# A change to a kernel

A Trainium2 kernel in raw Bass. Each change is traced through the code before it is run; then its result is given, and at the end why.

## The inputs

The reference program's inputs, by name, type and shape:

~~~text
x: float32 [32, 128, 128]
ctx_1024: float32 [32, 128, 128]
mask_BxS2_if1: int32 [32, 128]
mask_BxS2_ik1: int32 [32, 128]
L0_xattn_W0: float32 [128, 128]
L0_xattn_W1: float32 [128, 128]
L0_ffn_router_w: float32 [8, 128]
L0_ffn_w1: float32 [8, 512, 128]
L0_ffn_b1: float32 [8, 512]
L0_ffn_w2: float32 [8, 128, 512]
L0_ffn_b2: float32 [8, 128]
L1_xattn_Wq: float32 [128, 128]
L1_xattn_bq: float32 [128]
L1_xattn_Wk: float32 [128, 128]
L1_xattn_bk: float32 [128]
L1_xattn_Wv: float32 [128, 128]
L1_xattn_bv: float32 [128]
L1_xattn_Wp: float32 [128, 128]
L1_xattn_bp: float32 [128]
L1_ffn_router_w: float32 [8, 128]
L1_ffn_router_b: float32 [8]
L1_ffn_W: float32 [8, 128, 256]
L1_ffn_V: float32 [8, 128, 256]
L1_ffn_W_out: float32 [8, 256, 128]
L2_xattn_ln1_w: float32 [128]
L2_xattn_ln1_b: float32 [128]
L2_xattn_ln2_w: float32 [128]
L2_xattn_ln2_b: float32 [128]
L2_xattn_Wq: float32 [128, 1024]
L2_xattn_Wkv: float32 [128, 2048]
L2_xattn_Wo: float32 [1024, 128]
L2_ffn_gate_w: float32 [128, 8]
L2_ffn_gate_up_w: float32 [8, 128, 512]
L2_ffn_down_w: float32 [8, 256, 128]
L3_xattn_Wq_w: float32 [128, 128]
L3_xattn_Wq_b: float32 [128]
L3_xattn_Wk_w: float32 [128, 128]
L3_xattn_Wk_b: float32 [128]
L3_ffn_gate_w: float32 [128, 8]
L3_ffn_w1: float32 [8, 128, 512]
L3_ffn_b1: float32 [8, 512]
L3_ffn_w2: float32 [8, 512, 128]
L3_ffn_b2: float32 [8, 128]
~~~

## The kernel

This version passes the check below. Parts that the changes do not touch are left out, as marked.

~~~python
from contextlib import ExitStack
import concourse.bass as bass
from concourse import mybir
import numpy as np
ALU = mybir.AluOpType
ACT = mybir.ActivationFunctionType
AX = mybir.AxisListType
F32 = mybir.dt.float32
BF16 = mybir.dt.bfloat16
I32 = mybir.dt.int32
U32 = mybir.dt.uint32
F32R = mybir.dt.float32r
P = 128
B = 32
G = 4
NG = B // G
E = 8
# ... lines 18 to 20 left out
MASKED = -1e30
# ... lines 22 to 24 left out
TILES_TOP2 = (2 * B * P + E * (P - 1)) // P + 1
TILES_TOP1 = (B * P + E * (P - 1)) // P + 1
TILES_CAP = E * CAPACITY // P
BIAS_PARTS = [("L0_ffn_b1", E * H1), ("L3_ffn_b1", E * H1), ("L0_ffn_b2", E * P), ("L3_ffn_b2", E * P),
              ("L1_xattn_bq", P), ("L1_xattn_bk", P), ("L1_xattn_bv", P), ("L1_xattn_bp", P)]
BIAS_AT = {}
_at = 0
for _n, _w in BIAS_PARTS:
    BIAS_AT[_n] = (_at, _w)
    _at += _w
BIAS_WIDTH = _at
ROUTER_B_AT = BIAS_WIDTH
BIAS_TOTAL = BIAS_WIDTH + P
class Steps:
    def __init__(self, counter, names):
        self.base, self.names = counter.value, names
        self.counter, self.seen = counter, 0
# ... lines 42 to 49 left out
        self.counter.value = self.base + turns * len(self.names)
class Chain:
    def __init__(self, eng):
        self.eng = eng
    def link(self, ins=None):
        self.eng.drain()
class Counter:
    def __init__(self, sem):
        self.sem, self.value = sem, 0
# ... lines 59 to 69 left out
def build(nc, A, out):
    with ExitStack() as top:
        names = set()
        def sb_in(ctx, name, shape, dt=F32):
            while name in names:
                name += "_"
            names.add(name)
            return ctx.enter_context(nc.sbuf_tensor(name, shape, dt))
        def sb(name, shape, dt=F32):
            return sb_in(top, name, shape, dt)
        def counter(name):
            return Counter(top.enter_context(nc.semaphore(name)))
        ps = top.enter_context(nc.psum_tensor("psum_banks", [P, 8, 512], F32))
        bank = [ps[:, i, :] for i in range(8)]
        X = sb("x_rows", [P, B, P])
        XN = sb("normed_rows", [P, B, P])
        Y1 = sb("gathered_rows", [P, B, P])
        CT = sb("ctx_rows", [P, B, P])
        CTT = sb("ctx_turned", [P, B, P])
        SETA1 = sb("expert_w1_a", [P, E * H1])
        SETA2 = sb("expert_w2_a", [P, E * H1])
        SETB = sb("expert_w_b", [P, 2 * E * H1])
        SETB1, SETB2 = SETB[:, 0:E * H1], SETB[:, E * H1:2 * E * H1]
        ident = sb("ident", [P, P])
        tri = sb("tri", [P, P], BF16)
        ones = sb("ones", [P, P], BF16)
        iota8 = sb("iota8", [P, E])
        blocks = sb("head_blocks", [P, P + 16])
        wsmall = sb("wsmall", [P, 8, P])
        router = sb("router", [P, 4, E])
        rows3 = sb("bias_rows", [3, 2 * E * P + 4 * P + P], BF16)
        cols = sb("bias_cols", [P, 6])
# ... lines 102 to 107 left out
        tile_expert = sb("tile_expert", [1, TILES_TOP2], I32)
        iota_tile = sb("iota_tile", [P, TILES_TOP2])
        iota_slot = sb("iota_slot", [P, P])
        row_number = sb("row_number", [P, B])
        mask = sb("mask_row", [1, B * P], BF16)
        xn = nc.dram_tensor("normed_rows_dram", [B * P, P], F32).ap()
        ys = nc.dram_tensor("expert_rows", [TILES_TOP2 * P, P], F32).ap()
# ... lines 115 to 124 stand in the diff
        act_done = counter("act_done")
        dve_done = counter("dve_done")
        pool_done = counter("pool_done")
        bias_stored = counter("bias_stored")
        rows_loaded = counter("rows_loaded")
# ... lines 130 to 149 left out
        weights_b = counter("weights_b")
        weights_x = counter("weights_x")
        y_turned = counter("y_turned")
        y_hi = counter("y_hi")
        y_kept = counter("y_kept")
        y_added = counter("y_added")
        def group(t, g):
# ... lines 157 to 284 stand in the diff
        def norm_scales(ch, dve, var, rstd, work):
            half, sq = work[:, 0, :], work[:, 1, :]
            bits = work[:, 2, :].bitcast(I32)
            ch.link(dve.tensor_scalar(sq, var, EPS, None, ALU.add))
            dve.tensor_scalar(half, sq, -0.5, None, ALU.mult)
            ch.link(dve.tensor_scalar(bits, sq.bitcast(I32), 1, None, ALU.logical_shift_right))
            ch.link(dve.tensor_scalar(rstd.bitcast(I32), bits, -1.0, RSQRT_SEED, ALU.mult, ALU.add))
            for _ in range(3):
# ... lines 293 to 300 stand in the diff
            for j in range(W * G):
                dve.bn_aggr(st["mv"][:, j, :], st["stats"][:, j, :])
            ch.link()
            norm_scales(ch, dve, st["mv"][:, :, 1], st["rstd"][:, :], st["work"])
            for w in range(W):
                if free:
                    free(w)
# ... lines 308 to 316 left out
        def close_streams(SS, ctx=False):
# ... lines 318 to 340 left out
        def tail_norms(dve, ch, i, SS, st, T, free=None):
            norm_all(dve, ch, st, lambda w: x_tile(i * W + w), lambda w: tile_in(T[w]["tl"]["rows"]),
                     lambda w, ins: ins.then_inc(SS[w].dve.sem, SS[w].DVE.tick("tail_normed")), free)
        def tail_dve(dve, ch, g, i, S, tl, logits_bank):
# ... lines 345 to 354 left out
            dve.tensor_copy(flat(group(IX, g)), flat(tl["ix"][:, :, :])).then_inc(S.dve.sem, S.DVE.tick("logits_kept"))
# ... lines 356 to 372 left out
        def tail_act(act, g, i, S, tl, turn_bank):
            act.wait_ge(S.pe.sem, S.PE.at(i, "turn_tail"))
            act.copy(flat(tl["turned"][:, :, :]), turn_bank[:, :]).then_inc(S.act.sem, S.ACT.tick("tail_turned"))
            yield
            act.copy(flat(group(XN, g)), flat(tl["rows"][:, :, :])).then_inc(S.act.sem, S.ACT.tick("tail_kept"))
            yield
        def turn_before(steps, i):
            return i * len(steps.names) + steps.base
        def streams(pe=(), act=(), dve=(), pool=(), tail=True):
            t = TAIL if tail else {}
            return [Stream(c, list(pe) + t.get("pe", []), list(act) + t.get("act", []), list(dve) + t.get("dve", []),
                           list(pool) + t.get("pool", [])) for c in stream_counters]
        def carve(big, at, shape):
            n = int(np.prod(shape[1:]))
            v = big[:, at:at + n]
            return v.rearrange("p (a b) -> p a b", b=shape[2]) if len(shape) == 3 else v
        def turn_group(pe, bank_, src):
# ... lines 390 to 396 stand in the diff
                             act=["ctx_turned", "keys_kept"] + [f"{n}{h}" for h in range(2) for n in ("u_turned", "exp", "p_turned")],
                             dve=["u_normed", "max0", "u_new", "max1"], pool=["x_and_u"])
                T = []
                for w in range(W):
                    t = {"keys": carve(SETA1, w * 2 * G * P, [P, 2, G * P]), "cg": carve(SETA2, w * 2 * G * P, [P, G, P]),
                         "probsT": carve(SETA2, (2 * w + 1) * G * P, [P, G, P]), "u": sb_in(ph, "u_rows", [P, G, P]),
                         "uT": sb_in(ph, "u_turned", [P, G, P]), "probs": sb_in(ph, "probs", [P, G, P]),
                         "xu": sb_in(ph, "x_plus_u", [P, G, P]),
                         "sums": sb_in(ph, "sums", [P, 2, G]), "nmax": sb_in(ph, "neg_max", [P, 2, G]), "rinv": sb_in(ph, "rinv", [P, 2, G]),
                         "A": bank[2 * w], "B": bank[2 * w + 1]}
# ... lines 407 to 416 stand in the diff
                        if more:
                            pool.wait_ge(S.pe.sem, S.PE.at(i, "turn_ctx"))
                            copy_ctx(w, i + 1, S, t)
                        yield
# ... lines 421 to 429 stand in the diff
                @block.tensor
                def _(pe):
                    def body(w, i, S, t):
                        g, A_, B_ = i * W + w, t["A"], t["B"]
                        pe.wait_ge(S.dve.sem, turn_before(S.DVE, i))
# ... lines 435 to 443 left out
                        for h in range(2):
# ... lines 445 to 456 left out
                            pe.wait_ge(S.act.sem, S.ACT.at(i, f"p_turned{h}"))
                            for j in range(G):
                                ins = pe.matmul(A_[:, j * P:(j + 1) * P], t["probsT"][:, j, :], flat(CT[:, bass.ds(g * G + j, 1), :]), start=True, stop=True)
# ... lines 460 to 466 stand in the diff
                def _(act):
                    def body(w, i, S, t):
                        g, A_, B_ = i * W + w, t["A"], t["B"]
                        act.wait_ge(S.pe.sem, S.PE.at(i, "turn_ctx"))
                        act.copy(flat(group(CTT, g)), A_[:, :]).then_inc(S.act.sem, S.ACT.tick("ctx_turned"))
# ... lines 472 to 474 left out
                        act.copy(t["keys"][:, 1, :], A_[:, :]).then_inc(S.act.sem, S.ACT.tick("keys_kept"))
                        yield
                        for h in range(2):
                            act.wait_ge(S.pe.sem, S.PE.at(i, f"turn_u{h}"))
                            act.copy(flat(t["uT"][:, :, :]), B_[:, :]).then_inc(S.act.sem, S.ACT.tick(f"u_turned{h}"))
# ... lines 480 to 486 left out
                            act.copy(flat(t["probsT"]), B_[:, :]).then_inc(S.act.sem, S.ACT.tick(f"p_turned{h}"))
# ... lines 488 to 492 left out
                def _(dve):
                    ch = Chain(dve)
                    def body(w, i, S, t):
                        g, A_ = i * W + w, t["A"]
                        for h in range(2):
                            dve.wait_ge(S.pe.sem, S.PE.at(i, f"scores{h}"))
                            dve.tensor_reduce(t["nmax"][:, h, :], A_[:, :].rearrange("p (j l) -> p j l", j=G), AX.X, ALU.max, negate=True).then_inc(S.dve.sem, S.DVE.tick(f"max{h}"))
# ... lines 500 to 506 left out
                            for j in range(G):
                                dst, add = (t["u"][:, j, :], t["u"][:, j, :]) if h == 0 else (x_tile(g)(j), t["xu"][:, j, :])
                                ins = dve.scalar_tensor_tensor(dst, A_[:, j * P:(j + 1) * P], t["rinv"][:, h, j:j + 1], add, ALU.mult, ALU.add)
                            if h == 0:
# ... lines 511 to 521 stand in the diff
                close_streams(SS, ctx=True)
        attention_0()
        EIGHT = 8
        def route(layer, top, capacity):
            n_tiles = {0: TILES_TOP2, 1: TILES_CAP, 2: TILES_TOP2, 3: TILES_TOP1}[layer]
            with ExitStack() as ph:
# ... lines 528 to 552 left out
                def _(sp):
                    sp.dma_start(xn.rearrange("(t p) d -> p t d", p=P), XN[:, :, :]).then_inc(rows_stored.sem, 16)
                    sp.wait_ge(rows_stored.sem, rows_stored.value + 16)
# ... lines 556 to 562 left out
                def _(pool):
                    def eight(i, s, first):
                        pool.wait_ge(tiles_marked.sem, i + (marked0 + 1))
                        pool.tensor_tensor(hot_tile[:, s, :, :], hot_tile[:, s, :, :].bitcast(F32),
                                           pair_row[:, :, :].rearrange("p b k -> p (b k)")[:, bass.ds(i * EIGHT, EIGHT)].unsqueeze(2).to_broadcast([P, EIGHT, n_tiles]),
                                           ALU.mult).then_inc(pairs_made.sem, 1)
                    eights(pool, eight)
                dv, pv, av = dve_done.value, pe_done.value, act_done.value
                @block.vector
                def _(dve):
# ... lines 573 to 585 left out
                    if top == 2:
                        dve.tensor_tensor(ohb[:, :, :], oh[:, 0, :, :], oh[:, 1, :, :], ALU.add).then_inc(dve_done.sem, 1)
                        dve.tensor_tensor(expo[:, :, 0], MX[:, :, 1], MX[:, :, 0], ALU.subtract).then_inc(dve_done.sem, 1)
                    else:
                        dve.tensor_copy(ohb[:, :, :], oh[:, 0, :, :]).then_inc(dve_done.sem, 1)
                        dve.tensor_tensor(expo[:, :, :], LG[:, :, :], MX[:, :, 0:1].to_broadcast([P, B, E]), ALU.subtract).then_inc(dve_done.sem, 1)
                    dve.wait_ge(pe_done.sem, pv + 1)
# ... lines 593 to 627 left out
                    ch.link(dve.scalar_tensor_tensor(slot_row[:, :], slot_tile[:, :], -float(P), slots, ALU.mult, ALU.add))
                    eights(dve, eight)
                    if not capacity:
                        ch.link(dve.tensor_tensor(tcmp[:, 0:n_tiles, :], iota_tile[0:1, 0:n_tiles].unsqueeze(2).to_broadcast([1, n_tiles, E]),
# ... lines 632 to 638 stand in the diff
                    if top == 2:
                        ch.link(dve.tensor_scalar(tmp[:, :, 0], expo[:, :, 1], 1.0, None, ALU.add))
                        ch.link(dve.reciprocal(WT[:, 0, :], tmp[:, :, 0]))
                        ch.link(dve.tensor_tensor(WT[:, 1, :], WT[:, 0, :], expo[:, :, 1], ALU.mult))
                        if capacity:
                            dve.tensor_tensor(WT[:, :, :], WT[:, :, :], keep[:, :, :], ALU.mult)
# ... lines 645 to 648 left out
                def _(act):
                    act.wait_ge(dve_done.sem, dv + 2)
                    if top == 2:
                        act.activation(expo[:, :, 1], expo[:, :, 0], ACT.Exp).then_inc(act_done.sem, 1)
# ... lines 653 to 662 stand in the diff
                    pe.matmul(bank[0][:, 0:B * E], tri[:, :], ohb[:, :, :].rearrange("p b e -> p (b e)"), start=True, stop=True)
# ... lines 664 to 678 stand in the diff
                            ins = pe.matmul(bank[7][:, 0:n_tiles], hot_row[:, s, r, :], hot_tile[:, s, r, :], start=first and s == 0 and r == 0, stop=True, skip_group_check=True)
                        ins.then_inc(pairs_summed.sem, 1)
# ... lines 681 to 688 stand in the diff
        def experts(layer):
            n_tiles = {0: TILES_TOP2, 1: TILES_CAP, 2: TILES_TOP2, 3: TILES_TOP1}[layer]
            W1, W2 = (SETA1, SETA2) if layer in (0, 2) else (SETB1, SETB2)
            gated = layer in (1, 2)
            NC = 2 if gated else 4
            UNROLL = 4
            with ExitStack() as ph:
# ... lines 696 to 719 left out
                def _(sp):
                    if not gated:
                        at, width = BIAS_AT[f"L{layer}_ffn_b1"]
                        sp.dma_start(b1[:, :], bias_dram[:, at:at + width]).then_inc(rows_loaded.sem, 16)
                    if layer in (0, 2):
                        load_expert_weights(sp, layer + 1)
                @block.gpsimd
                def _(pool):
                    for j in range(n_tiles):
                        if j >= 4:
                            pool.wait_ge(rows_turned.sem, j + (rows_turned.value - 3))
                        pool.indirect_dma_start(xr[:, j % 4, :], None, xn, bass.IndirectOffsetOnAxis(ap=SOURCE[:, j:j + 1], axis=0)).then_inc(sorted_in[j % 4].sem, 16)
                @block.tensor
                def _(pe):
                    if not gated:
                        pe.wait_ge(rows_loaded.sem, b1_here)
# ... lines 736 to 738 left out
                    def turn_rows(j, u):
                        if exists(j):
# ... lines 741 to 744 left out
                            pe.transpose(bank[u % 2][:, 0:P], xr[:, u, :], ident[:, :]).then_inc(rows_turned.sem, 1)
# ... lines 746 to 817 left out
                def _(dve):
                    def step(k, u):
# ... lines 820 to 824 left out
                        if gated and exists(j):
                            dve.wait_ge(gates_kept.sem, j + (gates_kept.value + 1))
                            half = 0 if layer == 1 else 256
                            dve.tensor_tensor(hid[:, s, :], bank[2 + s][:, half:half + 256], gat[:, s, :], ALU.mult).then_inc(hidden_kept.sem, 1)
# ... lines 829 to 851 left out
        def gather_group(pool, g, top):
            for t in range(g * G, (g + 1) * G):
                for k in range(top):
                    dst = (XN, Y1)[k]
                    pool.indirect_dma_start(dst[:, t, :], None, ys, bass.IndirectOffsetOnAxis(ap=POS[:, k, t:t + 1], axis=0)).then_inc(gathered[g % 2].sem, 16)
# ... lines 857 to 863 left out
        def load_expert_weights(sp, layer):
# ... lines 865 to 877 left out
            for dst, src in srcs:
                sp.dma_start(dst, src).then_inc(done.sem, 16)
            done.value += 16 * len(srcs)
        def combine_and_store(top):
            with nc.Block() as block:
                @block.gpsimd
                def _(pool):
                    gather_turns(pool, top)
                @block.vector
                def _(dve):
                    ch = Chain(dve)
                    with dve.Fori(0, NG) as g:
                        dve.wait_ge(rows_here.sem, g + (rows_here.value + 1))
                        combine(dve, ch, g, top)
                        dve.sem_inc(combined.sem, 1)
                @block.sync
                def _(sp):
                    with sp.Fori(0, NG) as g:
                        sp.wait_ge(combined.sem, g + 1)
                        sp.dma_start(out[bass.ds(g * G, G), :, :].rearrange("t p d -> p t d"), group(X, g)).then_inc(stored.sem, 16)
                    sp.wait_ge(stored.sem, 16 * NG)
# ... lines 899 to 907 left out
        def attention_1(top_before):
            with ExitStack() as ph:
# ... lines 910 to 924 left out
                st = norm_tiles(ph)
                block = ph.enter_context(nc.Block())
                @block.gpsimd
                def _(pool):
                    def copy_ctx(i):
                        for w in range(W):
                            if i:
                                pool.wait_ge(SS[w].pe.sem, SS[w].PE.at(i - 1, "v"))
                            pool.tensor_copy(flat(T[w]["ctx"]), flat(group(CTT, i * W + w))).then_inc(ctx_copied[w].sem, 1)
                    gather_turns(pool, top_before, copy_ctx)
                @block.vector
                def _(dve):
# ... lines 937 to 941 left out
                    def soft_heads(i, S, t, src, name, at):
                        dst, red = t[name], t["red"]
                        dve.wait_ge(S.pe.sem, S.PE.at(i, name))
                        ch.link(dve.tensor_reduce(red[:, at, :], heads(src), AX.X, ALU.max))
                        dve.tensor_tensor(heads(dst), heads(src), wide(red[:, at, :]), ALU.subtract).then_inc(S.dve.sem, S.DVE.tick(f"{name}_less"))
# ... lines 947 to 950 left out
                        dve.tensor_tensor(heads(dst), heads(dst), wide(red[:, at + 1, :]), ALU.mult).then_inc(S.dve.sem, S.DVE.tick(f"{name}_soft"))
                        yield
                    def body(w, i, S, t):
# ... lines 954 to 957 left out
                        dve.tensor_tensor(t["kvm"][:, :, P:VX], B_[:, 0:G].unsqueeze(2).to_broadcast([P, G, 16]),
                                          blocks[:, P:VX].unsqueeze(1).to_broadcast([P, G, 16]), ALU.mult).then_inc(S.dve.sem, S.DVE.tick("kv_masked"))
# ... lines 960 to 970 left out
                    with dve.Fori(0, TURNS) as i:
                        weave(soft_heads(i, SS[w], T[w], T[w]["A"][:, :], "k", 0) for w in range(W))
                        combine_turn(dve, ch, i, top_before)
                        norm_all(dve, ch, st, lambda w: x_tile(i * W + w), lambda w: tile_in(T[w]["u"]),
                                 lambda w, ins: ins.then_inc(SS[w].dve.sem, SS[w].DVE.tick("u_normed")),
                                 lambda w: dve.wait_ge(SS[w].act.sem, turn_before(SS[w].ACT, i)))
# ... lines 977 to 981 left out
                def _(act):
                    def body(w, i, S, t):
                        g, A_, B_ = i * W + w, t["A"], t["B"]
                        def keep(step, name, dst):
                            act.wait_ge(S.pe.sem, S.PE.at(i, step))
                            act.copy(flat(t[dst][:, :, :]), B_[:, :]).then_inc(S.act.sem, S.ACT.tick(name))
# ... lines 988 to 1006 left out
                def _(pe):
# ... lines 1008 to 1014 left out
                    def body(w, i, S, t):
                        g, A_, B_ = i * W + w, t["A"], t["B"]
                        pe.wait_ge(S.dve.sem, turn_before(S.DVE, i))
                        pe.wait_ge(ctx_copied[w].sem, i + (ctx_copied[w].value + 1))
                        biased(A_, 1, t["ctx"], wsmall[:, 3, :]).then_inc(S.pe.sem, S.PE.tick("k"))
                        biased(B_, 2, t["ctx"], wsmall[:, 4, :]).then_inc(S.pe.sem, S.PE.tick("v"))
# ... lines 1021 to 1026 left out
                        biased(A_, 0, t["uT"], wsmall[:, 2, :]).then_inc(S.pe.sem, S.PE.tick("q"))
# ... lines 1028 to 1048 left out
                        biased(A_, 3, t["uT"], wsmall[:, 5, :]).then_inc(S.pe.sem, S.PE.tick("proj"))
# ... lines 1050 to 1058 left out
        def attention_2_norms(top_before):
            with ExitStack() as ph:
# ... lines 1061 to 1063 left out
                st = norm_tiles(ph)
                block = ph.enter_context(nc.Block())
                @block.sync
                def _(sp):
                    load_expert_weights(sp, 2)
                @block.gpsimd
                def _(pool):
                    gather_turns(pool, top_before)
                @block.vector
                def _(dve):
# ... lines 1074 to 1076 left out
                    def signal(name):
# ... lines 1078 to 1087 left out
                def _(pe):
                    def body(w, i, S, t):
                        for src, b_, step, normed in (("c", t["A"], "turn_c", "c"), ("u", t["B"], "turn_l", "l")):
                            pe.wait_ge(S.dve.sem, S.DVE.at(i, normed))
                            pe.wait_ge(S.act.sem, turn_before(S.ACT, i))
                            turn_group(pe, b_, tile_in(t[src])).then_inc(S.pe.sem, S.PE.tick(step))
                            yield
                    with pe.Fori(0, TURNS) as i:
                        weave(body(w, i, SS[w], T[w]) for w in range(W))
                @block.scalar
                def _(act):
                    def body(w, i, S, t):
                        for b_, dst, step, kept, at in ((t["A"], 0, "turn_c", "c_kept", 2), (t["B"], P, "turn_l", "l_kept", 4)):
                            act.wait_ge(S.pe.sem, S.PE.at(i, step))
                            act.activation(KVT[:, bass.ds((i * W + w) * G, G), dst:dst + P], b_[:, :].rearrange("p (j d) -> p j d", d=P), ACT.Identity, scale=cols[:, at:at + 1],
                                           bias=cols[:, at + 1:at + 2]).then_inc(S.act.sem, S.ACT.tick(kept))
                            yield
                    with act.Fori(0, TURNS) as i:
                        weave(body(w, i, SS[w], T[w]) for w in range(W))
                close_streams(SS)
                close_gathers(top_before)
        def attention_2():
            with ExitStack() as ph:
                wqk = carve(SETA2, 2048, [P, HEADS, P])
                wvo = carve(flat(Y1[:, :, :]), 2048, [P, HEADS, P])
                raw = {"q_k_v": flat(Y1[:, 0:24, :]), "o": flat(XN[:, 24:32, :])}
# ... lines 1114 to 1124 left out
                with nc.Block() as block:
                    p0, a0 = pe_done.value, act_done.value
                    @block.sync
                    def _(sp):
                        sp.dma_start(raw["q_k_v"][:, 0:INNER], A["L2_xattn_Wq"]).then_inc(weights_x.sem, 16)
                        sp.dma_start(raw["q_k_v"][:, INNER:3 * INNER], A["L2_xattn_Wkv"]).then_inc(weights_x.sem, 16)
                        sp.dma_start(raw["o"].rearrange("p (c d) -> p c d", d=P), A["L2_xattn_Wo"].rearrange("(c p) d -> p c d", p=P)).then_inc(weights_x.sem, 16)
# ... lines 1132 to 1149 left out
                    def _(act):
                        for k in range(6):
                            act.wait_ge(pe_done.sem, p0 + k + 1)
                            act.copy(turned[:, k * 512:(k + 1) * 512], bank[k][:, :]).then_inc(act_done.sem, 1)
                        for k in range(8):
                            act.wait_ge(pe_done.sem, p0 + 6 + k + 1)
                            dst = (wqk if k < 4 else wvo)[:, :, :].rearrange("p (q i r) d -> p q i r d", q=2, r=2)[:, k % 4 // 2, :, k % 2, :]
                            src = bank[k][:, :].rearrange("p (i d) -> p i d", d=P)
                            ins = act.mul(dst, src, float(HD) ** -0.5) if k < 4 else act.copy(dst, src)
                        ins.then_inc(act_done.sem, 1)
# ... lines 1160 to 1174 left out
                def signal(eng, S, sem, name, ins):
# ... lines 1176 to 1191 left out
                def _(pool):
                    def copy(b, s):
                        y = flat(KVT[:, bass.ds(b, 1), :])
                        pool.tensor_copy(yparts[:, 2 * s, :], y)
                        pool.tensor_copy(flat(ycopy[:, :, :]), y)
                        pool.drain()
                        pool.tensor_tensor(yparts[:, 2 * s + 1, :], y, yparts[:, 2 * s, :].bitcast(F32), ALU.subtract).then_inc(pool_done.sem, 1)
                    copy(0, 0)
                    pool.wait_ge(y_turned.sem, y_turned.value + 1)
                    copy(1, 1)
                    with pool.Fori(1, B // 2) as i:
                        for s in range(2):
                            pool.wait_ge(y_turned.sem, i * 2 + (s + y_turned.value))
                            copy(i * 2 + s, s)
# ... lines 1206 to 1320 left out
                def _(pe):
                    pe.wait_ge(act_done.sem, act_done.value)
                    all_steps(pe_step)(pe)
                @block.scalar
                def _(act):
                    all_steps(act_step)(act)
                @block.vector
                def _(dve):
                    all_steps(dve_step)(dve)
                    add_rows(dve, B, LAST + 1)
# ... lines 1331 to 1334 left out
        def tail_only(layer):
            with ExitStack() as ph:
                SS = streams()
                T = [{"tl": tail_tiles(ph, sb_in(ph, "tail_rows", [P, G, P]), sb_in(ph, "tail_turned", [P, G, P]))} for w in range(W)]
                st = norm_tiles(ph)
                block = ph.enter_context(nc.Block())
                @block.vector
                def _(dve):
                    ch = Chain(dve)
                    with dve.Fori(0, TURNS) as i:
                        tail_norms(dve, ch, i, SS, st, T, lambda w: dve.wait_ge(SS[w].act.sem, turn_before(SS[w].ACT, i)))
                        weave(tail_dve(dve, ch, i * W + w, i, SS[w], T[w]["tl"], bank[2 * w]) for w in range(W))
                @block.tensor
                def _(pe):
                    with pe.Fori(0, TURNS) as i:
                        weave(tail_pe(pe, i, SS[w], T[w]["tl"], layer, bank[2 * w + 1], bank[2 * w]) for w in range(W))
                @block.scalar
                def _(act):
                    with act.Fori(0, TURNS) as i:
                        weave(tail_act(act, i * W + w, i, SS[w], T[w]["tl"], bank[2 * w + 1]) for w in range(W))
                close_streams(SS)
        def attention_3(top_before):
            SCALE = float(P) ** -0.5
            with ExitStack() as ph:
# ... lines 1359 to 1369 left out
                st = norm_tiles(ph)
# ... lines 1371 to 1373 left out
                def _(sp):
                    sp.dma_start(mask[:, :], mask_dram[1:2, :]).then_inc(masks_loaded.sem, 16)
                @block.gpsimd
                def _(pool):
                    gather_turns(pool, top_before)
# ... lines 1379 to 1491 left out
~~~

## The check

Each version is built for the chip and then run in the instruction-level simulator with its race detector on. The run must end, and the outputs must be finite and agree with the reference within bounds. A version can fail by a data race, a semaphore race, a deadlock, NaN or inf, wrong values, a read of memory that it has not written, or a refusal by the build. The simulator fills memory that was never written with NaN and refuses most reads of bytes that still belong to an earlier tile.

## Change 1, to the kernel above

~~~diff
--- before.py
+++ after.py
@@ -115,10 +115,16 @@
         bias_dram = nc.dram_tensor("bias_split", [3, BIAS_TOTAL], BF16).ap()
         mask_dram = nc.dram_tensor("mask_rows", [2, B * P], BF16).ap()
         loaded = counter("loaded")
-        x_loaded = counter("x_loaded")
-        ctx_loaded = counter("ctx_loaded")
         masks_loaded = counter("masks_loaded")
         W = 4
+        TURNS = NG // W
+        x_loaded = [counter(f"x_loaded{w}") for w in range(W)]
+        ctx_loaded = [counter(f"ctx_loaded{w}") for w in range(W)]
+        first_weights = counter("first_weights")
+        mask_words = counter("mask_words")
+        mask_made = counter("mask_made")
+        bias_split_made = counter("bias_split_made")
+        masks_split_made = counter("masks_split_made")
         stream_counters = [[counter(f"{n}{w}") for n in ("pe_step", "act_step", "dve_step", "pool_step")] for w in range(W)]
         ctx_copied = [counter(f"ctx_copied{w}") for w in range(W)]
         pe_done = counter("pe_done")
@@ -157,128 +163,109 @@
             return t[:, bass.ds(g * G, G), :]
         def flat(ap):
             return ap.rearrange("p a d -> p (a d)")
+        wraw = Y1[:, 0:6, :]
+        NBC = BIAS_TOTAL // P
+        braw = sb("bias_raw", [P, NBC])
+        mask_i = flat(XN[0:1, :, :]).bitcast(I32)
+        def group_rows(name, i, w):
+            at = (i * W + w) * G
+            return A[name][at:at + G].rearrange("t p d -> p t d")
         with ExitStack() as ph:
-            wraw = sb_in(ph, "small_raw", [P, 6, P])
-            rraw = sb_in(ph, "router_raw", [E, 2, P])
-            NBC = BIAS_TOTAL // P
-            braw = sb_in(ph, "bias_raw", [P, NBC])
-            bres = sb_in(ph, "bias_rest", [P, 2, NBC])
-            bsp = sb_in(ph, "bias_split_sb", [P, 3, NBC], BF16)
-            mraw = sb_in(ph, "mask_raw", [P, 2, B], I32)
-            mbf = sb_in(ph, "mask_bf", [P, 2, B], BF16)
             block = ph.enter_context(nc.Block())
-            n_loads = 0
             @block.sync
             def _(sp):
-                nonlocal n_loads
-                def load(dst, src):
-                    nonlocal n_loads
-                    sp.dma_start(dst, src).then_inc(loaded.sem, 16)
-                    n_loads += 1
-                sp.wait_ge(dve_done.sem, 1)
-                for name, width in BIAS_PARTS:
-                    at = BIAS_AT[name][0] // P
-                    src = A[name] if len(A[name].shape) == 1 else A[name].rearrange("e f -> (e f)")
-                    load(braw[:, at:at + width // P], src.rearrange("(p c) -> p c", p=P))
-                load(braw[0:E, NBC - 1:NBC], A["L1_ffn_router_b"].rearrange("(e a) -> e a", a=1))
-                for m, name in enumerate(("mask_BxS2_if1", "mask_BxS2_ik1")):
-                    load(mraw[:, m, :], A[name].rearrange("b (q c) -> (b q) c", c=B))
-                for i, name in enumerate(("L1_xattn_Wq", "L1_xattn_Wk", "L1_xattn_Wv", "L1_xattn_Wp",
-                                          "L3_xattn_Wq_w", "L3_xattn_Wk_w")):
-                    load(wraw[:, i, :], A[name])
-                load(wsmall[:, 0, :], A["L0_xattn_W0"])
-                load(wsmall[:, 1, :], A["L0_xattn_W1"])
-                load(rraw[:, 0, :], A["L0_ffn_router_w"])
-                load(rraw[:, 1, :], A["L1_ffn_router_w"])
-                load(router[:, 2, :], A["L2_ffn_gate_w"])
-                load(router[:, 3, :], A["L3_ffn_gate_w"])
-                for i, name in enumerate(("L3_xattn_Wq_b", "L3_xattn_Wk_b", "L2_xattn_ln1_w", "L2_xattn_ln1_b",
-                                          "L2_xattn_ln2_w", "L2_xattn_ln2_b")):
-                    load(cols[:, i:i + 1], A[name].rearrange("(p a) -> p a", a=1))
-                sp.wait_ge(dve_done.sem, 4)
-                for k in range(3):
-                    for name, width in BIAS_PARTS + [("router_b", P)]:
-                        at = BIAS_AT.get(name, (ROUTER_B_AT,))[0]
-                        sp.dma_start(bias_dram[k, at:at + width].rearrange("(p c) -> p c", p=P),
-                                     bsp[:, k, at // P:(at + width) // P]).then_inc(bias_stored.sem, 16)
-                for m in range(2):
-                    sp.dma_start(mask_dram[m, :].rearrange("(p c) -> p c", p=P), mbf[:, m, :]).then_inc(bias_stored.sem, 16)
-                sp.wait_ge(bias_stored.sem, 16 * (3 * (len(BIAS_PARTS) + 1) + 2))
-                sp.dma_start(mask[:, :], mask_dram[0:1, :]).then_inc(masks_loaded.sem, 16)
-                at = BIAS_AT["L0_ffn_b2"][0]
-                sp.dma_start(rows3[:, :], bias_dram[:, at:at + 2 * E * P + 5 * P]).then_inc(rows_loaded.sem, 16)
-                sp.dma_start(SETB1[:, :].rearrange("p (c h) -> p c h", h=P), A["L0_ffn_w1"].rearrange("e (c p) h -> p (e c) h", p=P)).then_inc(weights_b.sem, 16)
-                sp.dma_start(SETB2[:, :].rearrange("p (e f) -> p e f", e=E), A["L0_ffn_w2"].rearrange("e h f -> h e f")).then_inc(weights_b.sem, 16)
+                for w in range(W):
+                    sp.dma_start(group(X, w), group_rows("x", 0, w)).then_inc(x_loaded[w].sem, 16)
+                sp.dma_start(mask_i, A["mask_BxS2_if1"].rearrange("(a b) s -> a (b s)", a=1)).then_inc(mask_words.sem, 16)
+                sp.dma_start(router[:, 0, :], A["L0_ffn_router_w"].rearrange("e h -> h e"), allow_slow_non_contiguous=True).then_inc(first_weights.sem, 16)
             @block.gpsimd
             def _(pool):
                 for c in stream_counters:
                     pool.drain().then_inc(c[3].sem, 1)
-                pool.memset(blocks[:, :], 1.0).then_inc(pool_done.sem, 1)
+                pool.memset(ident[:, :], 0.0).then_inc(pool_done.sem, 1)
                 pool.wait_ge(pool_done.sem, 1)
+                pool.affine_select(out=ident[:, :], in_=ident[:, :], compare_op=ALU.not_equal, fill=1.0, base=0,
+                                   pattern=[[-1, P]], channel_multiplier=1)
+                pool.memset(blocks[:, :], 1.0)
+                pool.memset(tri[:, :], 1.0)
+                pool.iota(iota8[:, :], [[1, E]], base=0, channel_multiplier=0, allow_small_or_imprecise_dtypes=True)
+                pool.iota(iota_tile[:, :], [[1, TILES_TOP2]], base=0, channel_multiplier=0, allow_small_or_imprecise_dtypes=True)
+                pool.iota(iota_slot[:, :], [[1, P]], base=0, channel_multiplier=0, allow_small_or_imprecise_dtypes=True)
+                pool.iota(row_number[:, :], [[P, B]], base=0, channel_multiplier=1, allow_small_or_imprecise_dtypes=True).then_inc(pool_done.sem, 1)
+                pool.wait_ge(pool_done.sem, 2)
+                pool.affine_select(out=tri[:, :], in_=tri[:, :], compare_op=ALU.is_gt, fill=0.0, base=0,
+                                   pattern=[[1, P]], channel_multiplier=-1)
                 for base, sign in ((0, 1), (7, -1)):
                     pool.affine_select(out=blocks[:, 0:P].rearrange("p (h c) -> p h c", c=8), in_=blocks[:, 0:P].rearrange("p (h c) -> p h c", c=8),
                                        compare_op=ALU.is_ge, fill=0.0, base=base, pattern=[[-8 * sign, 16], [0, 8]], channel_multiplier=sign)
                     pool.affine_select(out=blocks[:, P:P + 16], in_=blocks[:, P:P + 16], compare_op=ALU.is_ge, fill=0.0, base=base,
                                        pattern=[[-8 * sign, 16]], channel_multiplier=sign).then_inc(pool_done.sem, 1)
-                    pool.wait_ge(pool_done.sem, 2 if sign == 1 else 3)
-                pool.memset(ident[:, :], 0.0).then_inc(pool_done.sem, 1)
-                pool.memset(tri[:, :], 1.0).then_inc(pool_done.sem, 1)
-                pool.iota(iota8[:, :], [[1, E]], base=0, channel_multiplier=0,
-                          allow_small_or_imprecise_dtypes=True).then_inc(pool_done.sem, 1)
-                pool.iota(iota_tile[:, :], [[1, TILES_TOP2]], base=0, channel_multiplier=0,
-                          allow_small_or_imprecise_dtypes=True).then_inc(pool_done.sem, 1)
-                pool.iota(iota_slot[:, :], [[1, P]], base=0, channel_multiplier=0, allow_small_or_imprecise_dtypes=True)
-                pool.iota(row_number[:, :], [[P, B]], base=0, channel_multiplier=1, allow_small_or_imprecise_dtypes=True)
-                pool.wait_ge(pool_done.sem, 7)
-                pool.affine_select(out=ident[:, :], in_=ident[:, :], compare_op=ALU.not_equal, fill=1.0, base=0,
-                                   pattern=[[-1, P]], channel_multiplier=1).then_inc(pool_done.sem, 1)
-                pool.affine_select(out=tri[:, :], in_=tri[:, :], compare_op=ALU.is_gt, fill=0.0, base=0,
-                                   pattern=[[1, P]], channel_multiplier=-1).then_inc(pool_done.sem, 1)
+                    pool.wait_ge(pool_done.sem, 3 if sign == 1 else 4)
             @block.vector
             def _(dve):
                 for c in stream_counters:
                     dve.drain().then_inc(c[2].sem, 1)
+                dve.memset(ones[:, :], 1.0)
                 dve.memset(braw[:, :], 0.0).then_inc(dve_done.sem, 1)
-                dve.memset(ones[:, :], 1.0).then_inc(dve_done.sem, 1)
-                ch = Chain(dve)
-                dve.wait_ge(loaded.sem, 16 * n_loads)
-                for m in range(2):
-                    ins = dve.tensor_scalar(mbf[:, m, :], mraw[:, m, :], 0.0, MASKED, ALU.is_equal, ALU.mult)
-                ins.then_inc(dve_done.sem, 1)
-                ch.link(dve.tensor_copy(bsp[:, 0, :], braw[:, :]))
-                ch.link(dve.tensor_tensor(bres[:, 0, :], braw[:, :], bsp[:, 0, :], ALU.subtract))
-                ch.link(dve.tensor_copy(bsp[:, 1, :], bres[:, 0, :]))
-                ch.link(dve.tensor_tensor(bres[:, 1, :], bres[:, 0, :], bsp[:, 1, :], ALU.subtract))
-                dve.tensor_copy(bsp[:, 2, :], bres[:, 1, :]).then_inc(dve_done.sem, 1)
             @block.tensor
             def _(pe):
                 for c in stream_counters:
                     pe.drain().then_inc(c[0].sem, 1)
-                pe.wait_ge(pool_done.sem, 9)
-                pe.wait_ge(loaded.sem, 16 * n_loads)
-                for i in range(6):
-                    ins = pe.transpose(bank[i // 4][:, (i % 4) * P:(i % 4 + 1) * P], wraw[:, i, :], ident[:, :])
-                for i in range(2):
-                    ins = pe.transpose(bank[2][:, i * E:(i + 1) * E], rraw[:, i, :], ident[0:E, 0:E])
-                ins.then_inc(pe_done.sem, 1)
             @block.scalar
             def _(act):
                 for c in stream_counters:
                     act.drain().then_inc(c[1].sem, 1)
-                act.dma_start(CT[:, :, :], A["ctx_1024"].rearrange("t p d -> p t d")).then_inc(ctx_loaded.sem, 16)
-                act.dma_start(X[:, :, :], A["x"].rearrange("t p d -> p t d")).then_inc(x_loaded.sem, 16)
-                act.wait_ge(pe_done.sem, 1)
-                act.copy(flat(wsmall[:, 2:6, :]), bank[0][:, :])
-                act.copy(flat(wsmall[:, 6:8, :]), bank[1][:, 0:2 * P])
-                act.copy(flat(router[:, 0:2, :]), bank[2][:, 0:2 * E]).then_inc(act_done.sem, 1)
-        loaded.value = 16 * n_loads
-        pe_done.value, act_done.value, dve_done.value, pool_done.value = 1, 1, 4, 9
-        bias_stored.value = 16 * (3 * (len(BIAS_PARTS) + 1) + 2)
-        rows_loaded.value, masks_loaded.value = 16, 16
+                for w in range(W):
+                    act.dma_start(group(CT, w), group_rows("ctx_1024", 0, w)).then_inc(ctx_loaded[w].sem, 16)
+                act.dma_start(wsmall[:, 0, :], A["L0_xattn_W0"]).then_inc(first_weights.sem, 16)
+                act.dma_start(wsmall[:, 1, :], A["L0_xattn_W1"]).then_inc(first_weights.sem, 16)
+        dve_done.value, pool_done.value = 1, 4
         for cs in stream_counters:
             for c in cs:
                 c.value = 1
-        weights_b.value = 32
+        def load_the_rest(sp, bsp, mbf, mraw):
+            def load(dst, src, by_element=False):
+                sp.dma_start(dst, src, allow_slow_non_contiguous=by_element).then_inc(loaded.sem, 16)
+                loaded.value += 16
+            for w in range(W):
+                sp.wait_ge(ctx_loaded[w].sem, 16)
+                sp.dma_start(group(CT, W + w), group_rows("ctx_1024", 1, w)).then_inc(ctx_loaded[w].sem, 16)
+                sp.wait_ge(x_loaded[w].sem, 16)
+                sp.dma_start(group(X, W + w), group_rows("x", 1, w)).then_inc(x_loaded[w].sem, 16)
+            for name, width in BIAS_PARTS:
+                at = BIAS_AT[name][0] // P
+                src = A[name] if len(A[name].shape) == 1 else A[name].rearrange("e f -> (e f)")
+                load(braw[:, at:at + width // P], src.rearrange("(p c) -> p c", p=P))
+            load(braw[0:E, NBC - 1:NBC], A["L1_ffn_router_b"].rearrange("(e a) -> e a", a=1))
+            for m, name in enumerate(("mask_BxS2_if1", "mask_BxS2_ik1")):
+                load(mraw[:, m, :], A[name].rearrange("b (q c) -> (b q) c", c=B))
+            split_here = loaded.value
+            sp.dma_start(SETB1[:, :].rearrange("p (c h) -> p c h", h=P), A["L0_ffn_w1"].rearrange("e (c p) h -> p (e c) h", p=P)).then_inc(weights_b.sem, 16)
+            sp.dma_start(SETB2[:, :].rearrange("p (e f) -> p e f", e=E), A["L0_ffn_w2"].rearrange("e h f -> h e f")).then_inc(weights_b.sem, 16)
+            for i, name in enumerate(("L1_xattn_Wq", "L1_xattn_Wk", "L1_xattn_Wv", "L1_xattn_Wp",
+                                      "L3_xattn_Wq_w", "L3_xattn_Wk_w")):
+                load(wraw[:, i, :], A[name])
+            load(router[:, 1, :], A["L1_ffn_router_w"].rearrange("e h -> h e"), True)
+            load(router[:, 2, :], A["L2_ffn_gate_w"])
+            load(router[:, 3, :], A["L3_ffn_gate_w"])
+            for i, name in enumerate(("L3_xattn_Wq_b", "L3_xattn_Wk_b", "L2_xattn_ln1_w", "L2_xattn_ln1_b",
+                                      "L2_xattn_ln2_w", "L2_xattn_ln2_b")):
+                load(cols[:, i:i + 1], A[name].rearrange("(p a) -> p a", a=1))
+            sp.wait_ge(bias_split_made.sem, 3)
+            for k in range(3):
+                for name, width in BIAS_PARTS + [("router_b", P)]:
+                    at = BIAS_AT.get(name, (ROUTER_B_AT,))[0]
+                    sp.dma_start(bias_dram[k, at:at + width].rearrange("(p c) -> p c", p=P),
+                                 bsp[:, k, at // P:(at + width) // P]).then_inc(bias_stored.sem, 16)
+            sp.wait_ge(masks_split_made.sem, 1)
+            sp.dma_start(mask_dram[1, :].rearrange("(p c) -> p c", p=P), mbf[:, 1, :]).then_inc(bias_stored.sem, 16)
+            bias_stored.value = 16 * (3 * (len(BIAS_PARTS) + 1) + 1)
+            sp.wait_ge(bias_stored.sem, bias_stored.value)
+            at = BIAS_AT["L0_ffn_b2"][0]
+            sp.dma_start(rows3[:, :], bias_dram[:, at:at + 2 * E * P + 5 * P]).then_inc(rows_loaded.sem, 16)
+            sp.wait_ge(loaded.sem, loaded.value)
+            return split_here
+        rows_loaded.value, weights_b.value = 16, 32
         R_B2 = {"L0": 0, "L3": E * P}
         R_SMALL = 2 * E * P
         R_ROUTER = R_SMALL + 4 * P
@@ -293,8 +280,10 @@
                 ch.link(dve.tensor_tensor(sq, rstd, rstd, ALU.mult))
                 ch.link(dve.tensor_tensor(sq, sq, half, ALU.mult))
                 ch.link(dve.scalar_tensor_tensor(rstd, sq, 1.5, rstd, ALU.add, ALU.mult))
-        def norm_all(dve, ch, st, src, dst, signal, free=None):
+        def norm_all(dve, ch, st, src, dst, signal, free=None, here=None):
             for w in range(W):
+                if here:
+                    here(w)
                 for j in range(G):
                     dve.bn_stats(st["stats"][:, w * G + j, :], src(w)(j))
             ch.link()
@@ -390,7 +379,6 @@
             for j in range(G):
                 ins = pe.transpose(bank_[:, j * P:(j + 1) * P], src(j), ident[:, :])
             return ins
-        TURNS = NG // W
         def attention_0():
             with ExitStack() as ph:
                 SS = streams(pe=["turn_ctx", "keys"] + [f"{n}{h}" for h in range(2) for n in ("turn_u", "scores", "turn_p", "mixed")],
@@ -407,10 +395,19 @@
                     t["tl"] = tail_tiles(ph, t["u"], t["uT"])
                     T.append(t)
                 st = norm_tiles(ph)
+                bres = sb_in(ph, "bias_rest", [P, 2, NBC])
+                bsp = sb_in(ph, "bias_split_sb", [P, 3, NBC], BF16)
+                mraw = sb_in(ph, "mask_raw", [P, 2, B], I32)
+                mbf = sb_in(ph, "mask_bf", [P, 2, B], BF16)
+                split_here = []
                 block = ph.enter_context(nc.Block())
+                @block.sync
+                def _(sp):
+                    split_here.append(load_the_rest(sp, bsp, mbf, mraw))
                 @block.gpsimd
                 def _(pool):
                     def copy_ctx(w, i, S, t):
+                        pool.wait_ge(ctx_loaded[w].sem, i * 16 + 16)
                         pool.tensor_copy(flat(t["cg"]), flat(group(CT, i * W + w))).then_inc(ctx_copied[w].sem, 1)
                     def body(w, i, S, t, more):
                         g = i * W + w
@@ -421,9 +418,23 @@
                         pool.wait_ge(S.dve.sem, S.DVE.at(i, "u_new"))
                         pool.tensor_tensor(flat(t["xu"][:, :, :]), flat(t["u"][:, :, :]), flat(group(X, g)), ALU.add).then_inc(S.pool.sem, S.POOL.tick("x_and_u"))
                         yield
-                    pool.wait_ge(ctx_loaded.sem, 16)
                     for w in range(W):
                         copy_ctx(w, 0, SS[w], T[w])
+                    pool.wait_ge(mask_words.sem, 16)
+                    for i in range(TURNS):
+                        at = slice(i * W * G * P, (i + 1) * W * G * P)
+                        pool.tensor_scalar(mask[:, at], mask_i[:, at], 0.0, MASKED, ALU.is_equal, ALU.mult).then_inc(mask_made.sem, 1)
+                    pool.wait_ge(loaded.sem, split_here[0])
+                    pool.tensor_scalar(mbf[:, 1, :], mraw[:, 1, :], 0.0, MASKED, ALU.is_equal, ALU.mult).then_inc(masks_split_made.sem, 1)
+                    pool.tensor_copy(bsp[:, 0, :], braw[:, :]).then_inc(bias_split_made.sem, 1)
+                    pool.drain()
+                    pool.tensor_tensor(bres[:, 0, :], braw[:, :], bsp[:, 0, :], ALU.subtract)
+                    pool.drain()
+                    pool.tensor_copy(bsp[:, 1, :], bres[:, 0, :]).then_inc(bias_split_made.sem, 1)
+                    pool.drain()
+                    pool.tensor_tensor(bres[:, 1, :], bres[:, 0, :], bsp[:, 1, :], ALU.subtract)
+                    pool.drain()
+                    pool.tensor_copy(bsp[:, 2, :], bres[:, 1, :]).then_inc(bias_split_made.sem, 1)
                     with pool.Fori(0, TURNS - 1) as i:
                         weave(body(w, i, SS[w], T[w], True) for w in range(W))
                     weave(body(w, TURNS - 1, SS[w], T[w], False) for w in range(W))
@@ -460,7 +471,8 @@
                             ins.then_inc(S.pe.sem, S.PE.tick(f"mixed{h}"))
                             yield
                         yield from tail_pe(pe, i, S, t["tl"], 0, B_, A_)
-                    pe.wait_ge(masks_loaded.sem, 16)
+                    pe.wait_ge(mask_made.sem, TURNS)
+                    pe.wait_ge(first_weights.sem, 48)
                     with pe.Fori(0, TURNS) as i:
                         weave(body(w, i, SS[w], T[w]) for w in range(W))
                 @block.scalar
@@ -511,11 +523,11 @@
                                 ins.then_inc(S.dve.sem, S.DVE.tick("u_new"))
                             yield
                         ch.link()
-                    dve.wait_ge(x_loaded.sem, 16)
                     with dve.Fori(0, TURNS) as i:
                         norm_all(dve, ch, st, lambda w: x_tile(i * W + w), lambda w: tile_in(T[w]["u"]),
                                  lambda w, ins: ins.then_inc(SS[w].dve.sem, SS[w].DVE.tick("u_normed")),
-                                 lambda w: dve.wait_ge(SS[w].act.sem, turn_before(SS[w].ACT, i)))
+                                 lambda w: dve.wait_ge(SS[w].act.sem, turn_before(SS[w].ACT, i)),
+                                 lambda w: dve.wait_ge(x_loaded[w].sem, i * 16 + 16))
                         weave(body(w, i, SS[w], T[w]) for w in range(W))
                         tail_norms(dve, ch, i, SS, st, T)
                         weave(tail_dve(dve, ch, i * W + w, i, SS[w], T[w]["tl"], T[w]["A"]) for w in range(W))
@@ -632,7 +644,7 @@
                                                   small[0:1, 1, :].unsqueeze(1).to_broadcast([1, n_tiles, E]), ALU.is_ge))
                         ch.link(dve.tensor_reduce(tsum[:, 0:n_tiles], tcmp[:, 0:n_tiles, :], AX.X, ALU.add))
                         dve.tensor_scalar(tile_expert[:, 0:n_tiles], tsum[:, 0:n_tiles], float(E - 1), None, ALU.min)
-                    dve.wait_ge(pe_done.sem, pv + 2 + (16 if layer == 0 else 0))
+                    dve.wait_ge(pe_done.sem, pv + 2 + (18 if layer == 0 else 0))
                     dve.tensor_copy(SOURCE[:, 0:n_tiles], bank[7][:, 0:n_tiles])
                     dve.wait_ge(act_done.sem, av + 1)
                     ch.link()
@@ -653,10 +665,11 @@
                     else:
                         act.activation(expo[:, :, :], expo[:, :, :], ACT.Exp).then_inc(act_done.sem, 1)
                     if layer == 0:
-                        for i in range(16):
+                        for i in range(18):
                             act.wait_ge(pe_done.sem, pv + 2 + i)
-                            dst = SETA1 if i < 8 else SETA2
-                            act.copy(dst[:, (i % 8) * 512:(i % 8 + 1) * 512], bank[2 + i % 6][:, :]).then_inc(act_done.sem, 1)
+                            n = 256 if i == 17 else 512
+                            dst = (SETA1, SETA2, flat(wsmall[:, 2:8, :]))[i // 8]
+                            act.copy(dst[:, (i % 8) * 512:(i % 8) * 512 + n], bank[2 + i % 6][:, 0:n]).then_inc(act_done.sem, 1)
                 @block.tensor
                 def _(pe):
                     pe.wait_ge(dve_done.sem, dv + 1)
@@ -664,15 +677,15 @@
                     pe.matmul(bank[1][:, 0:B * E], ones[:, :], ohb[:, :, :].rearrange("p b e -> p (b e)"), start=True, stop=True).then_inc(pe_done.sem, 1)
                     if layer == 0:
                         pe.wait_ge(weights_b.sem, weights_b.value)
-                        for i in range(16):
+                        for i in range(18):
                             if i >= 6:
                                 pe.wait_ge(act_done.sem, av + 2 + i - 6)
-                            raw = SETB1 if i < 8 else SETB2
-                            for j in range(4):
+                            raw = (SETB1, SETB2, flat(wraw[:, :, :]))[i // 8]
+                            for j in range(2 if i == 17 else 4):
                                 c = (i % 8) * 4 + j
                                 ins = pe.transpose(bank[2 + i % 6][:, j * P:(j + 1) * P], raw[:, c * P:(c + 1) * P], ident[:, :])
                             ins.then_inc(pe_done.sem, 1)
-                        pe.wait_ge(act_done.sem, av + 2 + 15)
+                        pe.wait_ge(act_done.sem, av + 2 + 17)
                     def eight(i, s, first):
                         pe.wait_ge(pairs_made.sem, i + (pairs0 + 1))
                         for r in range(EIGHT):
@@ -681,8 +694,8 @@
                     eights(pe, eight)
                     pe.drain().then_inc(pe_done.sem, 1)
             dve_done.value += 2
-            pe_done.value += 2 + (16 if layer == 0 else 0)
-            act_done.value += 1 + (16 if layer == 0 else 0)
+            pe_done.value += 2 + (18 if layer == 0 else 0)
+            act_done.value += 1 + (18 if layer == 0 else 0)
             rows_stored.value += 16
             for c in (tiles_marked, pairs_made, pairs_summed):
                 c.value += PAIRS // EIGHT
~~~

### Trace

Step 1. Hunks in the diff's order.
- Counters: `x_loaded` and `ctx_loaded` become lists of W = 4. New ones are `first_weights`, `mask_words`, `mask_made`, `bias_split_made` and `masks_split_made`. TURNS = 8 // 4 = 2 moves up.
- Setup block: `wraw` becomes `Y1[:, 0:6, :]`, `braw` becomes permanent, and `mask_i` is row 0 of XN as I32. SP and ACT issue only the first loads, and the Pool constants are reordered.
- `load_the_rest`: the other loads, the bias stores and the `rows3` load, now on SP inside `attention_0`.
- `norm_all`: gains `here`.
- `attention_0`: four small tiles, a SP body, mask and bias arithmetic on Pool, new waits in PE and DVE.
- `route(0)`: 16 transpose groups become 18, with `wraw` and `wsmall[:, 2:8]` in the last two.

Step 2. Setup on Pool. `memset(ident)` raises `pool_done` to 1 and the wait for 1 precedes the in-place `affine_select`. `memset(blocks)` and `memset(tri)` carry no increment; the `row_number` iota raises it to 2. Does 2 cover the memsets? The Trainium skill's GPSIMD page has each core work through its share in order, and an instruction complete when all eight cores are done, so a later completion includes the earlier ones. `tri` and `blocks` are then selected after the wait for 2. The loop raises 3 and 4, each awaited, which agrees with `pool_done.value = 4`.

Step 3. `braw` is zeroed by DVE with `dve_done` = 1, and the SP wait for it is gone. The loads into it now come in the next block. SP first passes `wait_ge(ctx_loaded[w].sem, 16)`, which says nothing of DVE, so the order rests on the end of the setup block. How a block ends is not printed; this remains a small doubt.

Step 4. X and CT by turn. First trip: SP loads group w (0 to 3), `x_loaded[w]` to 16. `load_the_rest` waits for 16 before it issues group W + w (4 to 7), which raises it to 32. DVE waits `i * 16 + 16`: 16 at i = 0, 32 at i = 1, the last trip. With the second DMA issued only after the first reached 16, the value 16 can come from the first alone. `ctx_loaded[w]` behaves the same, with Pool's `copy_ctx` waiting 16 and 32.

Step 5. Mask. The DMA fills 4096 words of XN's partition 0, and `mask_words` 16 is the only DMA on that counter. Pool makes two slices of 2048 and raises `mask_made` to 2; PE waits for TURNS = 2 before its loop. Could ACT's `flat(group(XN, g))` overwrite words still to be read? ACT waits for `turn_tail` first, which PE reaches only after `mask_made` 2. That order holds. The operands are SBUF, as Pool requires.

Step 6. `first_weights`: one DMA from SP, two from ACT, 48 in total. PE waits for 48, the full sum, so no mixture of partial increments can satisfy it early. The router view `e h -> h e` is [128, 8], equal to `router[:, 0, :]`.

Step 7. The counter `loaded` in `load_the_rest`. Eight bias parts, one router bias and two masks make 11 DMAs; `split_here = loaded.value` is 176. SP then issues two `weights_b` DMAs and, with no wait, six `wraw` loads, three router loads and six `cols` loads, all through
`sp.dma_start(dst, src, ...).then_inc(loaded.sem, 16)`.
The total is 26 DMAs, 416. Only after all of them does SP reach `sp.wait_ge(bias_split_made.sem, 3)`.

Pool waits `pool.wait_ge(loaded.sem, split_here[0])`, that is 176 of 416. Does 176 mean the first eleven landed? Up to 26 DMAs may be in flight on this counter. Suppose ten of the first eleven have landed (160) and the eleventh, `mraw[:, 1, :]`, has 8 engines outstanding (168). `wraw` load 0 has 128 partitions and so 16 engines; eight of these finishing early give 176. Pool then reads `mraw[:, 1, :]` before its last bytes.

Step 8. Could the queue's order exclude that? The DMA page says completion is not FIFO per issuing engine, and that a HWDGE DMA using k engines has 16 − k written at once. The `router_b` load on 8 partitions posts 8 before any data moves. The same page warns of exactly this: with two DMAs in flight on one semaphore, a wait can pass on the later DMA's early increments. The two `weights_b` transfers in between raise another counter and SP does not wait for them, so they close nothing. The wait at 176 can thus be met by different increments, and the reads of `braw` and `mraw` behind it are unordered with their DMAs.

Step 9. The other waits of that body. `wait_ge(loaded.sem, loaded.value)` is 416, the full sum. `bias_stored` is 16 × (27 + 1) = 448, also full. `bias_split_made` reaches 3 from one engine, with drains between the dependent Pool operations. `masks_split_made` reaches 1. Is there a cycle? SP waits for Pool's split, and Pool waits for loads that SP issued earlier; there is none. `rows3` has its own 16 on `rows_loaded`.

Step 10. `route(0)`. PE gives `pv` + 1, then 18 increments to `pv` + 19, then the drain at `pv` + 20; DVE waits `pv + 2 + 18`, which agrees. ACT i = 0 waits `pv` + 2, i = 8 `pv` + 10, i = 17 `pv` + 19. `act_done` reaches `av` + 19, PE's last wait. Group 16 uses bank 6 with 4 transposes; group 17 uses bank 7 with 2 (c = 4, 5) and copies 256 columns to 512:768 of the 768-wide `wsmall[:, 2:8]`. `wraw` is complete by the 416 wait. Whether lines 528 to 552 place a tile of `route` on Y1 is left out.

Step 11. `masks_loaded.value` is no longer 16, and `attention_3`'s wait on that counter is left out; nothing is concluded from it. The new tiles add about 2 KiB, and the full total cannot be formed from the printed lines.

Step 12. Weighing. The counts of `route`, the turn counters and the mask order hold. The fault is the partial wait for 176 on a counter that fifteen further unawaited DMAs also raise. It is present in the program on every run, though early reading of bytes depends on timing, so a detector of ambiguous waits should report it before any value suffers. The forecast is a semaphore race on `loaded` in `attention_0`. A data race on `braw` or `mraw` is the nearest other form. The main chance of a pass is that the detector takes one queue's increments as ordered.

Verdict before the run: it fails with a semaphore race (chance of passing: 24 in 100).

### Result

The version failed with a semaphore race.

~~~text
SemaphoreRace: Pool (I-219) waits for semaphore $100 loaded >= 176, which can be met by SP (I-144) (incremented it to 16), SP (I-145) (incremented it to 32), SP (I-146) (incremented it to 48), SP (I-147) (incremented it to 64), SP (I-148) (incremented it to 80), SP (I-149) (incremented it to 96), SP (I-150) (incremented it to 112), SP (I-151) (incremented it to 128), SP (I-152) (incremented it to 144), SP (I-153) (incremented it to 160), SP (I-154) (incremented it to 176) and also by SP (I-149) (incremented it to 96), SP (I-150) (incremented it to 112), SP (I-151) (incremented it to 128), SP (I-152) (incremented it to 144), SP (I-153) (incremented it to 160), SP (I-154) (incremented it to 176), SP (I-157) (incremented it to 192), SP (I-158) (incremented it to 208), SP (I-159) (incremented it to 224), SP (I-160) (incremented it to 240), SP (I-161) (incremented it to 256): on hardware the 
~~~

## Why change 1 failed

Another version passed the same check. Against the failing version (the hunks that bear on the fault; 2 others are left out):

~~~diff
--- before.py
+++ after.py
@@ -115,6 +115,7 @@
         bias_dram = nc.dram_tensor("bias_split", [3, BIAS_TOTAL], BF16).ap()
         mask_dram = nc.dram_tensor("mask_rows", [2, B * P], BF16).ap()
         loaded = counter("loaded")
+        split_raw = counter("split_raw")
         masks_loaded = counter("masks_loaded")
         W = 4
         TURNS = NG // W
@@ -224,9 +225,9 @@
             for c in cs:
                 c.value = 1
         def load_the_rest(sp, bsp, mbf, mraw):
-            def load(dst, src, by_element=False):
-                sp.dma_start(dst, src, allow_slow_non_contiguous=by_element).then_inc(loaded.sem, 16)
-                loaded.value += 16
+            def load(dst, src, by_element=False, c=loaded):
+                sp.dma_start(dst, src, allow_slow_non_contiguous=by_element).then_inc(c.sem, 16)
+                c.value += 16
             for w in range(W):
                 sp.wait_ge(ctx_loaded[w].sem, 16)
                 sp.dma_start(group(CT, W + w), group_rows("ctx_1024", 1, w)).then_inc(ctx_loaded[w].sem, 16)
@@ -235,11 +236,10 @@
             for name, width in BIAS_PARTS:
                 at = BIAS_AT[name][0] // P
                 src = A[name] if len(A[name].shape) == 1 else A[name].rearrange("e f -> (e f)")
-                load(braw[:, at:at + width // P], src.rearrange("(p c) -> p c", p=P))
-            load(braw[0:E, NBC - 1:NBC], A["L1_ffn_router_b"].rearrange("(e a) -> e a", a=1))
+                load(braw[:, at:at + width // P], src.rearrange("(p c) -> p c", p=P), c=split_raw)
+            load(braw[0:E, NBC - 1:NBC], A["L1_ffn_router_b"].rearrange("(e a) -> e a", a=1), c=split_raw)
             for m, name in enumerate(("mask_BxS2_if1", "mask_BxS2_ik1")):
-                load(mraw[:, m, :], A[name].rearrange("b (q c) -> (b q) c", c=B))
-            split_here = loaded.value
+                load(mraw[:, m, :], A[name].rearrange("b (q c) -> (b q) c", c=B), c=split_raw)
             sp.dma_start(SETB1[:, :].rearrange("p (c h) -> p c h", h=P), A["L0_ffn_w1"].rearrange("e (c p) h -> p (e c) h", p=P)).then_inc(weights_b.sem, 16)
             sp.dma_start(SETB2[:, :].rearrange("p (e f) -> p e f", e=E), A["L0_ffn_w2"].rearrange("e h f -> h e f")).then_inc(weights_b.sem, 16)
             for i, name in enumerate(("L1_xattn_Wq", "L1_xattn_Wk", "L1_xattn_Wv", "L1_xattn_Wp",
@@ -424,7 +422,7 @@
                     for i in range(TURNS):
                         at = slice(i * W * G * P, (i + 1) * W * G * P)
                         pool.tensor_scalar(mask[:, at], mask_i[:, at], 0.0, MASKED, ALU.is_equal, ALU.mult).then_inc(mask_made.sem, 1)
-                    pool.wait_ge(loaded.sem, split_here[0])
+                    pool.wait_ge(split_raw.sem, split_raw.value)
                     pool.tensor_scalar(mbf[:, 1, :], mraw[:, 1, :], 0.0, MASKED, ALU.is_equal, ALU.mult).then_inc(masks_split_made.sem, 1)
                     pool.tensor_copy(bsp[:, 0, :], braw[:, :]).then_inc(bias_split_made.sem, 1)
                     pool.drain()
~~~

Pool's `pool.wait_ge(loaded.sem, split_here[0])` waits for 176 on a semaphore that later DMAs also raise. `load` sends eight bias parts, one router bias and two masks, 11 × 16 = 176. Without waiting, SP then issues six `wraw`, three `router` and six `cols` loads on the same `loaded`, 416 in all.

The message gives two sets of eleven: I-144 to I-154, or I-149 to I-154 with I-157 to I-161. In the second, five later loads replace I-144 to I-148, so the count does not say which loads landed; with partial increments, as in step 7, `braw` may be incomplete when Pool copies it. The printed message is cut off. The rule, from the message and the Trainium skill's DMA page, is that a partial sum over DMAs in flight does not say which of them landed.

The passing kernel waited only for `16 * n_loads`, the full sum.

The repair gives the eleven loads `c=split_raw`, and Pool waits on `split_raw.sem` for `split_raw.value`, now the full 176. That is a cure: no smaller set of increments can reach it.

A chip can be harmed: the DMA page reports stale data on trn2 from DMAs in flight sharing a semaphore. A stale `braw` in this kernel is not run.

The trace in hindsight. Step 7 decided it: 11 loads make 176, 15 more make 416, and Pool waits only for the first figure. Step 8 rightly dismissed queue order. The message's second set uses whole later loads where step 7 used partial increments; both show the same ambiguity.

The tiles of `route` on Y1 (step 10) and `attention_3`'s wait on `masks_loaded` (step 11) rested on left-out lines, and the end of the setup block (step 3) on how a block ends, which is not printed. The other version keeps those parts and passed the check, which answers them for the simulator only. The data race on `braw` or `mraw` that step 12 names as another form has the same cause and goes with the repair.

To carry over. When one wait for a batch of DMAs is split into an early and a late wait, check that every DMA on the early wait's semaphore belongs to the early set, or is ordered after the wait or after the increments of that set; otherwise the early count can be met by later loads.
